# A change to a kernel

A Trainium2 kernel in raw Bass. Each change is traced through the code before it is run; then its result is given, and at the end why.

## The inputs

The reference program's inputs, by name, type and shape:

~~~text
x: float32 [6250, 64]
src: int32 [206250]
dst: int32 [206250]
edge_attr_48: float32 [206250, 48]
edge_type_3: int32 [206250]
L0_gnn_u: float32 [1, 16]
L0_gnn_W1: float32 [112, 256]
L0_gnn_b1: float32 [256]
L0_gnn_W2: float32 [256, 64]
L0_gnn_b2: float32 [64]
L1_gnn_W: float32 [128, 64]
L1_gnn_b: float32 [64]
L2_gnn_W_att: float32 [64, 512]
L2_gnn_att_src: float32 [8, 64]
L2_gnn_att_dst: float32 [8, 64]
L2_gnn_bias_att: float32 [64]
L2_gnn_W1: float32 [64, 128]
L2_gnn_b1: float32 [128]
L2_gnn_W2: float32 [128, 64]
L2_gnn_b2: float32 [64]
L2_gnn_ln1_g: float32 [64]
L2_gnn_ln1_b: float32 [64]
L2_gnn_ln2_g: float32 [64]
L2_gnn_ln2_b: float32 [64]
L3_gnn_W_rel: float32 [3, 64, 64]
L3_gnn_W_self: float32 [64, 64]
L3_gnn_b_self: float32 [64]
~~~

## The kernel

This version passes the check below. Parts that the changes do not touch are left out, as marked.

~~~python
import concourse.bass as bass
from concourse import mybir
from contextlib import ExitStack
f32, i32, bf16 = mybir.dt.float32, mybir.dt.int32, mybir.dt.bfloat16
ALU = mybir.AluOpType
ACT = mybir.ActivationFunctionType
X = mybir.AxisListType.X
P = 128
D = 64
FE = 48
HEADS = 8
HD = HEADS * D
HALF = 26
NACC = 4
JB = 7
BD = 16
GROUP = 4
QUAD = 8
RING = 6
SPLITS = 3
WORDS = SPLITS * HEADS // 2
ROW = D + 1 + WORDS
KEPT = D + 2
# ... lines 24 to 29 stand in the diff
    return [(0, a), (a, n)] if a < n else [(0, n)]
class Chain:
    KINDS = ("c", "hw", "sw") + tuple(f"side{n}{t}" for n in range(4) for t in ("", "hw"))
    UNIT = {k: 1 if k == "c" or k[-1].isdigit() else 16 for k in KINDS}
    def __init__(self, nc, ctx, name, loops=0):
        self.nc, self.ctx, self.name = nc, ctx, name
        self.loops, self.steps, self.prev = loops, [], None
    def prepare(self):
        used = {s[2] for s in self.steps} | ({"c", "pace"} if self.loops else set())
        self.sem = {k: self.ctx.enter_context(self.nc.semaphore(f"{self.name}_{k}")) for k in sorted(used)}
    def total(self):
        return {k: sum(self.UNIT[k] * n for _, _, kind, n, _ in self.steps if kind == k) for k in self.KINDS}
    def end(self):
        kind = self.steps[-1][2]
        n = self.total()[kind]
        return self.sem[kind], n * self.loops + 1 if self.loops else n
    def add(self, engine, fn, kind="c", n=1, join=False):
        self.steps.append((engine, fn, kind, n, join))
    def beside(self, engine, fn, dma=0, lane=0, join=False):
# ... lines 49 to 52 left out
    def emit(self, engine, eng, i):
        total, count = self.total(), dict.fromkeys(self.KINDS, 0)
        count["c"] = 1 if self.loops else 0
        before = "c"
        for n_step, (e, fn, kind, n, join) in enumerate(self.steps):
            if e == engine:
                if count[before]:
                    eng.wait_ge(self.sem[before], i * total[before] + count[before])
# ... lines 61 to 63 left out
                if self.loops and engine == "tensor":
                    eng.sem_inc(self.sem["pace"], 1)
                lanes = range(4) if join is True else join or (kind[4:5] if kind.startswith("side") else ())
                for k in self.KINDS[3:]:
                    if count[k] and int(k[4]) in [int(n) for n in lanes]:
                        eng.wait_ge(self.sem[k], count[k])
                done = fn(eng, i)
                if done is None:
                    eng.sem_inc(self.sem[kind], n)
                else:
                    for d in done if isinstance(done, list) else [done]:
                        d.then_inc(self.sem[kind], self.UNIT[kind])
# ... lines 76 to 79 left out
def run_lanes(chains, engine, eng):
# ... lines 81 to 87 left out
    if first.loops:
        if starts:
            for c in chains:
                eng.sem_inc(c.sem["c"], 1)
# ... lines 92 to 99 left out
def build(nc, x, src, dst, edge_attr, edge_type, w0a, b0a, w0b, b0b, w1, b1, watt, att_s, att_d, batt, wf1, bf1, wf2,
          bf2, g1, be1, g2, be2, w3, b3, out):
    N, E = x.shape[0], src.shape[0]
    T = -(-E // (P * 2 * HALF)) * 2 * HALF
    EP = P * T
    J = -(-(N + 1) // (P * JB)) * JB
    NP = P * J
    HI = NP // P
# ... lines 108 to 118 left out
    KW4 = -(-(EP // P + NP // BN) // P)
# ... lines 120 to 146 left out
    with top:
        def sb(name, shape, dt=f32, ctx=top):
            return ctx.enter_context(nc.sbuf_tensor(name, shape, dt))
        def sem(name, into=None):
            if into is None:
                return top.enter_context(nc.semaphore(name))
            into.append(nc.alloc_semaphore(name))
            return into[-1]
# ... lines 155 to 157 left out
        banks = top.enter_context(nc.psum_tensor("banks", [P, 8, 512], f32))
        ps = [banks[:, b, :] for b in range(8)]
        xs = sb("x_nodes", [P, J, D])
        hs = sb("h_nodes", [P, J, D])
        st = sb("node_stat", [P, J])
# ... lines 163 to 165 left out
        ident = sb("ident", [P, P])
        iota = sb("iota_row", [P, P])
# ... lines 168 to 175 left out
        idx = [sb(f"idx{h}", [P, HALF], i32) for h in range(2)]
        mask = [sb(f"mask{h}", [P, HALF]) for h in range(2)]
        def bc(ap, shape):
            return ap.to_broadcast(shape)
        def normalise(ch, dst_t, src_t, tmp, relu=True, gain=None, shift=None):
# ... lines 181 to 228 left out
        def tiles(bank, n, w=D):
# ... lines 230 to 234 left out
        src0, src0f = srcs[:, 0:T + HALF].bitcast(i32), srcs[:, T + HALF:2 * (T + HALF)]
        digits = sb("dst_digits", [P, 2 * T], f32, quads)
# ... lines 237 to 241 left out
        hist = sb("hist", [P, P], f32, l0)
# ... lines 243 to 245 left out
        zero = sb("zero", [P, 1024], f32, l0)
# ... lines 247 to 262 left out
        ch = chain("setup")
# ... lines 264 to 313 left out
        V = "vector"
# ... lines 315 to 322 left out
        ch.add(V, lambda e, i: e.tensor_scalar(dtmp[:, :], dst_i[:, :], 7, None, ALU.logical_shift_right))
        ch.add(V, lambda e, i: e.tensor_copy(dhi[:, :], dtmp[:, :]))
        ch.add(V, lambda e, i: e.tensor_tensor(prevf[:, :], edge_f[:, 1:2], edge_f[:, 2:3], ALU.is_equal))
        ch.add(V, lambda e, i: e.scalar_tensor_tensor(linkf[:, :], edge_f[:, 1:2], 1.0, prevf[:, :], ALU.add,
                                                      ALU.mult))
        ch.add(V, lambda e, i: e.tensor_scalar(linkf[:, :], linkf[:, :], -1.0, None, ALU.add))
        ch.add(V, lambda e, i: e.tensor_scalar(link[:, :, :], link[:, :, :], linkf[:, 0:1], None, ALU.is_equal),
# ... lines 330 to 344 stand in the diff
        num8 = sb("block_pieces", [P, HEADS], f32, nd)
        one8 = sb("ones_8", [P, HEADS], f32, nd)
        NC4 = P // BN
        cnt4 = sb("quad_edges", [P, NC4], f32, nd)
        num4_i = sb("quad_pieces_i", [P, NC4], i32, nd)
        num4 = sb("quad_pieces", [P, NC4], f32, nd)
        pad4 = sb("quad_padding", [P, NC4], f32, nd)
# ... lines 352 to 356 left out
        hot_lo = flat[:, 0:NC4 * P // 2].bitcast(bf16).rearrange("p (c k) -> p c k", k=P)
        hot_hi = flat[:, NC4 * P // 2:NC4 * (P // 2 + KW4)].bitcast(bf16).rearrange("p (n c k) -> p n c k", n=2, k=KW4)
        ones4 = sb("ones_row", [P, P], f32, nd)
        cum4 = sb("quad_counts", [P, 2, P], f32, nd)
        keep4 = sb("quad_keep_f", [P, P], f32, nd)
        base42 = sb("quad_count_base", [P, 2], f32, nd)
        k4 = sb("quad_number", [P, KW4], f32, nd)
# ... lines 364 to 370 stand in the diff
                                                  start=True, stop=True))
        tail0.add(V, lambda e, i: e.tensor_copy(before[0:HI, :], ps[5][0:HI, 0:1]))
        tail0.add(V, lambda e, i: e.tensor_scalar(cum[0:HI, :], cum[0:HI, :], before[0:HI, 0:1], None, ALU.add))
        tail0.add("sync", lambda e, i: [e.dma_start(end_d.rearrange("(a b) -> a b", b=P), cum[0:HI, :]),
                                        e.dma_start(cnt_d.rearrange("(a b) -> a b", b=P), hist[0:HI, :])], "hw", 2)
        tail0.add("sync", lambda e, i: [e.dma_start(endf[:, :], end_d.rearrange("(p j) -> p j", j=J)),
                                        e.dma_start(degf[:, :], cnt_d.rearrange("(p j) -> p j", j=J))], "hw", 2)
# ... lines 378 to 417 left out
        def quad_rows(e, i):
            e.reciprocal(rdeg[:, :], rdeg[:, :])
            e.scalar_tensor_tensor(node4[0:HI, :].rearrange("p (b d) -> p b d", d=BN),
                                   bc(thru4[0:HI, :].unsqueeze(2), [HI, NC4, BN]), float(BN),
                                   bc(iota[0:HI, 0:BN].unsqueeze(1), [HI, NC4, BN]), ALU.mult, ALU.add)
            return e.tensor_copy(thru4_i[0:HI, 0, :], thru4[0:HI, :])
        tail0.add(V, quad_rows)
        def quad_digits(e, i):
            e.tensor_scalar(thru4_i[0:HI, 1, :], thru4_i[0:HI, 0, :], 7, None, ALU.logical_shift_right)
            return e.tensor_scalar(thru4_i[0:HI, 2, :], thru4_i[0:HI, 0, :], P - 1, None, ALU.bitwise_and)
# ... lines 428 to 436 stand in the diff
                                                  bc(pad4[0:HI, :].unsqueeze(2), [HI, NC4, KW4]), ALU.mult))
# ... lines 438 to 451 stand in the diff
        tail0.add("tensor", lambda e, i: e.matmul(ps[4][0:KW4, 0:2], upper[0:KW4, 0:KW4], cum4[0:KW4, :, P - 1],
                                                  start=True, stop=True))
        tail0.add(V, lambda e, i: e.tensor_copy(base42[0:KW4, :], ps[4][0:KW4, 0:2]))
        def quad_totals(e, i):
            for n in range(2):
                last = e.tensor_scalar(cum4[0:KW4, n, :], cum4[0:KW4, n, :], base42[0:KW4, n:n + 1], None, ALU.add)
# ... lines 458 to 472 left out
        tail0.add("sync", lambda e, i: [e.dma_start(row_d.rearrange("(a b) -> a b", b=P), node4[0:HI, :]),
                                        e.dma_start(keep_d.rearrange("(a b) -> a b", b=P), keep4[0:KW4, :])], "hw", 2)
        tail0.add("sync", lambda e, i: e.dma_start(row4_f[:, :], row_d.rearrange("(p j) -> p j", j=J)), "hw")
        tail0.add(V, lambda e, i: e.tensor_scalar(row4_i[:, :], row4_f[:, :], -float(BN), None, ALU.add))
        normalise(tail0, hs, xs, part)
        tail0.add(V, lambda e, i: e.tensor_copy(both[:, :, 0:D], hs[:, :, :]))
        tail0.prepare()
# ... lines 480 to 500 stand in the diff
                def _(e):
                    def load(i, h, last=False):
                        e.wait_ge(s_pack, i * 2 + h + 1)
                        t0 = (i * 2 + h) * HALF
                        if last:
                            e.dma_start(attr[h][:, HALF - 1, :], zero[:, 0:FE]).then_inc(s_tail, 16)
# ... lines 507 to 510 left out
                        else:
                            e.dma_start(attr[h][:, :, :], attr_v[:, bass.ds(t0, HALF), :]).then_inc(s_attr[h], 16)
                    if LOOPS > 1:
                        with e.Fori(0, LOOPS - 1) as i:
                            load(i, 0)
                            load(i, 1)
                    load(LOOPS - 1, 0)
                    load(LOOPS - 1, 1, last=True)
                    tail0.run("sync", e)
# ... lines 520 to 571 stand in the diff
                            t0 = hh * HALF
                            e.wait_ge(s_stage, hh + 1)
                            for k, (lo, hi) in enumerate(GROUPS):
                                G, n, m = hh * NG + k, hi - lo, (h + k) % 2
                                e.wait_ge(s_psrc, G + 1)
# ... lines 577 to 588 stand in the diff
                            e.scalar_tensor_tensor(tgt[:, :], sfs[h][:, :], dumprow[:, 0:1], dups[h][:, :],
                                                   ALU.subtract, ALU.mult).then_inc(s_dup, 1)
                            e.wait_ge(s_dup, hh * 3 + 2)
# ... lines 592 to 631 stand in the diff
                    e.sem_inc(s_vfree, 1)
                    e.sem_inc(s_tgt, 2)
                    for k in range(NACC):
                        e.dma_start(acc_d[k][0:1, :], zero[0:1, 0:D]).then_inc(s_add[k], 16)
                    with e.Fori(0, LOOPS) as i:
                        for h in range(2):
# ... lines 638 to 653 stand in the diff
        with ExitStack() as ctx:
            agg = sb("agg", [P, J, D], f32, ctx)
            w0a_s = sb("w0a", [D + FE, 256], f32, ctx)
            w0b_s = sb("w0b", [P, 2, D], f32, ctx)
            b0a_s = sb("b0a", [P, 2], f32, ctx)
            b0b_s = sb("b0b", [P, D], f32, ctx)
            V = "vector"
# ... lines 661 to 666 left out
                e.dma_start(b0a_s[:, :], b0a), e.dma_start(b0b_s[:, :], b0b.partition_broadcast(P))], "hw", NACC + 4)
            def windows(e, i):
                for w in range(KW4):
                    for t, d in ((src_w4, srcp_d), (dst_w4, dstp_d)):
                        e.indirect_dma_start(t[:, w * P:(w + 1) * P], None, d.rearrange("(a b) -> a b", b=P),
                                             bass.IndirectOffsetOnAxis(ap=first4_i[:, w:w + 1], axis=1))\
                         .then_inc(s_win4[w // 5], 16)
# ... lines 674 to 680 stand in the diff
            ch.add(V, lambda e, i: e.tensor_tensor(xs[:, :, :], xs[:, :, :], bc(b0b_s[:, :].unsqueeze(1), [P, J, D]),
                                                   ALU.add))
            def mlp0(lp, k, lo, n, pb):
                step = sb(f"both_step{k}", [P, n, D + FE], f32, ctx)
                ct = sb(f"both_t{k}", [D + FE, n * P], f32, ctx)
                ht = sb(f"hidden_t{k}", [P, 2, n * P], f32, ctx)
                lp.add(V, lambda e, i: e.tensor_copy(step[:, :, :], both[:, bass.ds(i * JB + lo, n), :]))
# ... lines 688 to 716 left out
        def edge_pass(name, table, index, gbuf):
            LP = T // (2 * HALF)
            s_rows = [sem(f"{name}_rows{h}") for h in range(2)]
            s_st = [sem(f"{name}_store{h}") for h in range(2)]
            s_idx, s_pace, s_step, s_run = (sem(f"{name}_{n}") for n in ("staged", "pace", "step", "run"))
            with nc.Block() as block:
                @block.scalar
                def _(e):
                    with e.Fori(0, LP) as i:
                        for h in range(2):
                            hh = i * 2 + h
                            e.wait_ge(s_run, hh + 1)
                            e.copy(idx[h][:, :], index[:, bass.ds(hh * HALF, HALF)])
                            e.copy(mask[h][:, :], same[:, bass.ds(hh * HALF, HALF)]).then_inc(s_idx, 1)
                @block.gpsimd
                def _(e):
                    with e.Fori(0, LP) as i:
                        for h in range(2):
                            hh = i * 2 + h
                            e.wait_ge(s_idx, hh + 1)
                            e.sem_inc(s_pace, 1)
# ... lines 738 to 742 left out
                def _(e):
                    e.sem_inc(s_run, 2)
# ... lines 745 to 750 left out
                    with e.Fori(0, LP) as i:
                        for h in range(2):
                            hh = i * 2 + h
                            e.wait_ge(s_idx, hh + 1)
# ... lines 755 to 758 left out
                            e.wait_ge(s_step, (hh + 1) * HALF + 1)
                            e.sem_inc(s_run, 1)
                @block.sync
                def _(e):
# ... lines 763 to 766 left out
                    with e.Fori(0, LP) as i:
                        for h in range(2):
                            hh = i * 2 + h
                            e.wait_ge(s_run, hh + 3)
# ... lines 771 to 774 left out
        def collect(ch, res, table, tail, w, stores=()):
# ... lines 776 to 795 left out
        with ExitStack() as ctx:
# ... lines 797 to 817 left out
            (s_ld, s_cols, s_split, s_unp, s_wt, s_code, s_hot, s_built, s_evac, s_prod, s_scan, s_post, s_postc, s_zero) = (
                sem(f"quad_{n}", retired4) for n in (
                    "loads", "columns", "parts", "unpacked", "window_t", "codes", "onehots", "built", "evacuated",
                    "product", "scanned", "post", "post_copied", "zeroed"))
            s_st4 = [sem(f"quad_stored{k}", retired4) for k in range(2)]
# ... lines 823 to 834 left out
            with nc.Block() as block:
                @block.sync
                def _(e):
# ... lines 838 to 841 left out
                    for k in range(2):
                        e.sem_inc(s_st4[k], 16)
# ... lines 844 to 849 left out
                    for k in range(2):
                        e.wait_ge(s_st4[k], 16 * (KW4 + 1))
# ... lines 852 to 856 left out
                def _(e):
                    e.memset(sums[1][:, :, HP - 1], 0.0).then_inc(s_scan, 1)
                    e.tensor_copy(fold[0:D, :], ident[0:D, 0:D]).then_inc(s_zero, 1)
                    e.tensor_copy(fold[D:P, :], ident[D:P, D:P]).then_inc(s_zero, 1)
# ... lines 861 to 863 left out
                    def unpack(w):
# ... lines 865 to 867 left out
                        e.tensor_scalar(w_node[:, :], dst_w4[:, k], base4[:, b], None, ALU.subtract).then_inc(s_unp, 1)
                        e.tensor_scalar(w_i[:, 0, :], src_w4[:, k], P - 1, None, ALU.bitwise_and).then_inc(s_unp, 1)
                        e.tensor_scalar(w_i[:, 1, :], src_w4[:, k], 7, None, ALU.logical_shift_right).then_inc(s_unp, 1)
# ... lines 871 to 889 left out
                    def hots(i, s, q):
# ... lines 891 to 897 left out
                        last.then_inc(s_hot, 1)
# ... lines 899 to 934 left out
                def _(e):
                    e.sem_inc(s_evac, 2)
                    e.sem_inc(s_postc, 1)
# ... lines 938 to 960 left out
                    def post(i, s):
                        e.wait_ge(s_post, 2 * i + s + 1)
                        e.wait_ge(s_st4[s], 16 * i)
                        e.copy(outs[s][0:HP, :], ps[6][0:HP, 0:BN * D]).then_inc(s_postc, 1)
# ... lines 965 to 975 left out
                def _(e):
                    e.sem_inc(s_built, HOTS)
                    e.sem_inc(s_wt, 1)
                    e.sem_inc(s_post, 2)
# ... lines 980 to 986 left out
                    def build(i, s, q):
                        g = (2 * i + s) * NQD + q
                        e.wait_ge(s_hot, g + 1)
# ... lines 990 to 1082 left out
        s_rel = [sem(f"relations_stored{k}") for k in range(2)]
        def start_stores(e, sems, n):
            for s in sems:
                e.sem_inc(s, 16 * n)
# ... lines 1087 to 1100 left out
        with ExitStack() as ctx:
# ... lines 1102 to 1135 left out
            TG = [(j, min(j + 4, J)) for j in range(0, J, 4)]
            LB = 512 // (2 * HEADS)
            (s_w, s_att, s_wlog, s_tr, s_ht, s_log, s_asd, s_pk, s_hx, s_const, s_thru, s_rows, s_cnt, s_idx,
             s_f, s_wt, s_out, s_lf, s_lt, s_lout, s_kl, s_kls, s_fresh, s_sel) = (sem(f"l2p_{n}", used) for n in (
# ... lines 1140 to 1143 left out
            s_win = [sem(f"l2p_windows{k}", used) for k in range(KW // 4)]
            s_lwin = [sem(f"l2p_logit_windows{k}", used) for k in range(KW // 4)]
            s_split = sem("l2p_logit_parts", used)
            s_log2, s_lg = sem("l2p_logits_in_psum", used), sem("l2p_logits_copied", used)
# ... lines 1148 to 1153 left out
            with nc.Block() as block:
# ... lines 1155 to 1173 left out
                def _(e):
# ... lines 1175 to 1185 left out
                    for w in range(KW):
                        e.indirect_dma_start(src_w[:, w, :], None, srcp_d.rearrange("(a b) -> a b", b=P),
                                             bass.IndirectOffsetOnAxis(ap=start_i[:, w:w + 1], axis=1)).then_inc(s_win[w // 4], 16)
                        e.indirect_dma_start(dst_w[:, w, :], None, dstp_d.rearrange("(a b) -> a b", b=P),
                                             bass.IndirectOffsetOnAxis(ap=start_i[:, w:w + 1], axis=1)).then_inc(s_win[w // 4], 16)
                    e.wait_ge(s_asd, 16)
                    for w in range(KW):
                        e.indirect_dma_start(log_w[:, w, :, :].rearrange("p d a -> p (d a)"), None,
                                             asd_d.rearrange("(b d) a -> b (d a)", d=BD),
                                             bass.IndirectOffsetOnAxis(ap=blk_i[:, w:w + 1], axis=0)).then_inc(s_lwin[w // 4], 16)
                @block.tensor
                def _(e):
# ... lines 1198 to 1203 left out
                    def turn(k):
                        lo, hi = TG[k]
# ... lines 1206 to 1210 left out
                    def logits(k):
                        lo, hi = TG[k]
# ... lines 1213 to 1224 left out
                    for w in range(KW):
# ... lines 1226 to 1231 left out
                        e.transpose(ps[w % 2][:, 3 * P:4 * P], bc(blk[:, w:w + 1], [P, P]), ident[:, :]).then_inc(s_wt, 1)
                    for w in range(KW):
# ... lines 1234 to 1239 left out
                        e.transpose(ps[2 + w % 2][:, P:2 * P], es_f[w % 2][:, :, :].rearrange("p d a -> p (d a)"),
                                    ident[:, :]).then_inc(s_lt, 1)
                @block.scalar
                def _(e):
                    e.copy(pk[:, :, 0:D], hs[:, :, :]).then_inc(s_pk, 1)
                    for k, (lo, hi) in enumerate(TG):
# ... lines 1246 to 1248 left out
                        e.copy(ht[k % 2][:, 0:(hi - lo) * P], ps[2 + k % 2][0:D, 0:(hi - lo) * P]).then_inc(s_ht, 1)
                    e.wait_ge(s_fresh, 2)
                    for w in range(KW):
                        e.wait_ge(s_lt, w + 1)
                        e.copy(att_dst[:, w * P:(w + 1) * P], ps[2 + w % 2][:, 0:P]).then_inc(s_lout, 1)
                        e.copy(self_logit[:, w * P:(w + 1) * P], ps[2 + w % 2][:, P:2 * P]).then_inc(s_lout, 1)
                @block.vector
                def _(e):
# ... lines 1257 to 1273 left out
                    e.tensor_scalar(blk16[:, :], blk[:, :], float(BD), None, ALU.mult).then_inc(s_cnt, 1)
                    e.tensor_scalar(blk_i[:, :], blk[:, :], float(NB - 1), None, ALU.min).then_inc(s_cnt, 1)
                    e.scalar_tensor_tensor(skip[:, :], kidx[:, :], float(P), skip[:, :], ALU.mult,
                                           ALU.subtract).then_inc(s_cnt, 1)
                    e.wait_ge(s_cnt, 2 * KW + 3)
                    e.tensor_scalar(start_i[:, :], skip[:, :], float(EP), None, ALU.min).then_inc(s_idx, 1)
# ... lines 1280 to 1291 left out
                    e.sem_inc(s_log, 1)
                    parts = pk[:, :, D + 1:ROW].bitcast(bf16)
                    for n in range(SPLITS):
                        part = parts[:, :, n * HEADS:(n + 1) * HEADS]
# ... lines 1296 to 1298 left out
                        e.tensor_copy(part, left).then_inc(s_split, 1)
                        e.wait_ge(s_split, 2 * n + 1)
                        if n < SPLITS - 1:
                            e.tensor_tensor(rest[:, :, :], left, part, ALU.subtract).then_inc(s_split, 1)
                    e.sem_inc(s_pk, 2)
# ... lines 1304 to 1306 left out
                    for r in range(GROUP):
                        e.tensor_scalar(eqh[r][:, :], heads, prow[:, 0, r:r + 1], None, ALU.is_equal).then_inc(s_sel, 1)
# ... lines 1309 to 1315 left out
                    for r in range(GROUP):
                        e.scalar_tensor_tensor(eqd[r][:, :], digit[1], prow[:, SPLITS + 1, r:r + 1], eqd[r][:, :],
                                               ALU.is_equal, ALU.add).then_inc(s_sel, 1)
                    e.wait_ge(s_sel, (SPLITS + 2) * GROUP)
# ... lines 1320 to 1360 left out
        with ExitStack() as ctx:
# ... lines 1362 to 1370 left out
            part = [sb(f"piece_part_{u}", [P, W1, 1 + QUAD], f32, ctx) for u in range(2)]
# ... lines 1372 to 1375 left out
            s_got = [sem(f"l2_rows{u}") for u in range(RING)]
            s_kept = [sem(f"l2_kept_stored{u}") for u in range(RING)]
            (s_slot, s_pace, s_neq, s_as, s_tag, s_tagc, s_y, s_small, s_wrap, s_exp, s_turn, s_prob, s_sum, s_part, s_carry,
             s_run, s_out) = (sem(f"l2_{n}") for n in (
# ... lines 1380 to 1399 left out
            with nc.Block() as block:
                @block.gpsimd
                def _(e):
                    with e.Fori(0, ROUNDS) as i:
                        for u in range(RING):
                            j = i * RING + u
                            e.wait_ge(s_slot, j + 1)
                            e.wait_ge(s_sum, j + 1)
                            e.sem_inc(s_pace, 1)
# ... lines 1409 to 1413 left out
                def _(e):
                    e.sem_inc(s_exp, 2)
                    e.sem_inc(s_prob, 1)
                    e.sem_inc(s_tagc, 1)
                    e.sem_inc(s_part, 1)
                    e.sem_inc(s_out, 2)
                    def slot(i, u):
# ... lines 1421 to 1423 left out
                        e.copy(slots[u][:, :], slot_src[:, bass.ds(j * QUAD, QUAD)]).then_inc(s_slot, 1)
                    def logit_tags(i, u):
# ... lines 1426 to 1428 left out
                        e.copy(tags[u % 2][:, :, 0:SPLITS * HEADS], rows[u][:, :, D + 1:ROW].bitcast(bf16)).then_inc(s_as, 1)
# ... lines 1430 to 1443 left out
                    def prob_out(i, u):
                        j = i * RING + u
                        e.wait_ge(s_turn, j + 3)
                        e.wait_ge(s_sum, j + RING - 1)
                        e.copy(prob[u % 2][:, :, :], t8).then_inc(s_prob, 1)
                    def parts(i, u):
                        j = i * RING + u
                        e.wait_ge(s_sum, j + RING + 1)
# ... lines 1452 to 1454 left out
                    def run_out(i, u):
# ... lines 1456 to 1458 left out
                        e.copy(kept[u][:, :, 0:W1], acc[u % 2][:, :, 1:1 + QUAD].rearrange("p f r -> p r f")).then_inc(s_out, 1)
# ... lines 1460 to 1480 left out
                def _(e):
                    e.sem_inc(s_tag, 2)
                    e.sem_inc(s_y, 2)
                    e.sem_inc(s_turn, 2)
                    e.sem_inc(s_sum, RING)
# ... lines 1486 to 1495 left out
                    def spread(i, u):
                        j = i * RING + u
                        e.wait_ge(s_tagc, j + 2)
                        e.wait_ge(s_small, j * SMALL + 1)
                        for h in range(HALFQ):
                            for r in range(GROUP):
                                last = e.matmul(ps[1 + h][:, r * P:(r + 1) * P], pick[r][:, :], tagt[u % 2][:, h, :],
                                                start=True, stop=True)
                        last.then_inc(s_y, 1)
                    def sums(i, u):
# ... lines 1506 to 1511 left out
                        last.then_inc(s_sum, 1)
# ... lines 1513 to 1532 left out
                def _(e):
                    e.sem_inc(s_small, SMALL)
                    e.sem_inc(s_run, 2)
# ... lines 1536 to 1546 left out
                    def small(i, u, n):
# ... lines 1548 to 1574 left out
                        else:
# ... lines 1576 to 1582 left out
                            e.tensor_tensor(d[:, 1:1 + QUAD], d[:, 1:1 + QUAD], new, ALU.subtract).then_inc(s_small, 1)
                            if u == RING - 1:
                                e.tensor_copy(best[:, 0:1], best[:, RING * QUAD:RING * QUAD + 1]).then_inc(s_wrap, 1)
                    def carry(i, u):
                        j = i * RING + u
                        e.wait_ge(s_run, j + 2)
                        e.tensor_copy(part[u % 2][:, :, 0], acc[(u + 1) % 2][:, :, QUAD]).then_inc(s_carry, 1)
# ... lines 1590 to 1713 left out
                    def add(v):
                        e.wait_ge(s_self, v + 1)
                        e.wait_ge(s_mul, v + 1)
                        e.tensor_tensor(scaled[v % 2][0:BP, :, :], scaled[v % 2][0:BP, :, :], selfm[v % 2][0:BP, :, :],
                                        ALU.add).then_inc(s_add, 1)
# ... lines 1719 to 1916 left out
~~~

## The check

Each version is built for the chip and then run in the instruction-level simulator with its race detector on. The run must end, and the outputs must be finite and agree with the reference within bounds. A version can fail by a data race, a semaphore race, a deadlock, NaN or inf, wrong values, a read of memory that it has not written, or a refusal by the build. The simulator fills memory that was never written with NaN and refuses most reads of bytes that still belong to an earlier tile. The race detector takes semaphore waits and drains, with what follows from them, as order. Queue order serves between TensorE's matmuls and transposes, except in the row-tile case below; on another engine it does not order a compute instruction's write after an earlier compute instruction's read, whatever the distance. It also counts as data races, when nothing orders them, two engines on one PSUM bank and 32-partition quadrant, reads included; two matmuls from different row tiles of one tiling mode into one bank and quadrant; and two Pool instructions in which different Q7 cores both read or both write the same 16 partitions, the cores being counted from each operand's start partition. A wait on an engine's compute instruction covers its earlier compute instructions. Most reads of SBUF or PSUM bytes last written under another tensor's name are refused, padding included.

## Change 1, to the kernel above

~~~diff
--- before.py
+++ after.py
@@ -24,6 +24,9 @@
 BIG = 1e30
 BN = 4
 HOTS = 4
+HS = 20
+NZ = HALF - HS
+ZB = 10
 LN_EPS = 1e-5
 def rows_of(n):
     a = n // 16 * 16
@@ -330,15 +333,22 @@
                join=True)
         stage(ch)
         c0.close()
-        GROUPS = [(r, min(r + 4, HALF)) for r in range(0, HALF, 4)]
+        GROUPS = [(r, min(r + 4, HS)) for r in range(0, HS, 4)]
         NG = len(GROUPS)
-        assert NG % 2
+        assert NG % 2 and 2 * HS % NACC == 0 and NZ % 2 == 0
+        W0 = FE + 1
+        ZA = -(-J // ZB)
+        ZW = [min(ZB, J - a * ZB) * W0 for a in range(ZA)]
+        HAT = ps[ZA - 1][:, 448:448 + HI]
+        assert ZW[-1] <= 448 and ZA == 5
         nd = ExitStack()
         both = sb("both", [P, J, D + FE], f32, nd)
         part = sb("part", [P, J, D], f32, nd)
         cum = sb("cum", [P, P], f32, nd)
         before = sb("before", [P, 1], f32, nd)
         endf = sb("end_f", [P, J], f32, nd)
+        cntz = sb("counted_on_pe", [P, J], f32, nd)
+        hist_t = sb("hist_by_column", [P, HI], f32, nd)
         degf = sb("deg_f", [P, J], f32, nd)
         cnt8 = sb("block_edges", [P, HEADS], f32, nd)
         num8_i = sb("block_pieces_i", [P, HEADS], i32, nd)
@@ -364,7 +374,17 @@
         skip4 = sb("quad_skip", [P, KW4], f32, nd)
         row4_f = sb("quad_row_f", [P, J], f32, nd)
         tail0 = chain("nodes0_early")
-        tail0.add(V, lambda e, i: e.memset(cum[:, :], 1.0))
+        def z_out(e, i):
+            for a in range(ZA):
+                n = ZW[a] // W0
+                z = ps[a][:, 0:ZW[a]].rearrange("p (b f) -> p b f", f=W0)
+                e.tensor_copy(both[:, a * ZB:a * ZB + n, D:D + FE], z[:, :, 0:FE])
+                e.tensor_copy(cntz[:, a * ZB:a * ZB + n], z[:, :, FE])
+            e.memset(cum[:, :], 1.0)
+            return e.tensor_copy(hist_t[:, :], HAT)
+        tail0.add(V, z_out)
+        tail0.add("tensor", lambda e, i: e.transpose(ps[5][0:HI, 0:P], hist_t[:, :], ident[:, :]))
+        tail0.add(V, lambda e, i: e.tensor_copy(hist[0:HI, :], ps[5][0:HI, 0:P]))
         tail0.add(V, lambda e, i: e.tensor_tensor_scan(cum[0:HI, :], cum[0:HI, :], hist[0:HI, :], 0.0, ALU.mult,
                                                        ALU.add))
         tail0.add("tensor", lambda e, i: e.matmul(ps[5][0:HI, 0:1], upper[0:HI, 0:HI], cum[0:HI, P - 1:P],
@@ -428,9 +448,9 @@
         tail0.add(V, quad_digits)
         tail0.add(V, lambda e, i: e.tensor_copy(thru4_f[0:HI, :, :], thru4_i[0:HI, 1:3, :]))
         def quad_hots(e, i):
-            e.tensor_tensor(hot_hi[0:HI, 0, :, :], bc(ps[6][0:HI, 0:KW4].unsqueeze(1), [HI, NC4, KW4]),
+            e.tensor_tensor(hot_hi[0:HI, 0, :, :], bc(ps[7][0:HI, 0:KW4].unsqueeze(1), [HI, NC4, KW4]),
                             bc(thru4_f[0:HI, 0, :].unsqueeze(2), [HI, NC4, KW4]), ALU.is_equal)
-            return e.tensor_tensor(hot_lo[0:HI, :, :], bc(ps[6][0:HI, 0:P].unsqueeze(1), [HI, NC4, P]),
+            return e.tensor_tensor(hot_lo[0:HI, :, :], bc(ps[7][0:HI, 0:P].unsqueeze(1), [HI, NC4, P]),
                                    bc(thru4_f[0:HI, 1, :].unsqueeze(2), [HI, NC4, P]), ALU.is_equal)
         tail0.add(V, quad_hots)
         tail0.add(V, lambda e, i: e.tensor_tensor(hot_hi[0:HI, 1, :, :], hot_hi[0:HI, 0, :, :],
@@ -438,14 +458,14 @@
         def quad_hist(e, i):
             for n in range(2):
                 for c in range(NC4):
-                    last = e.matmul(ps[5 + 2 * n][0:KW4, 0:P], hot_hi[0:HI, n, c, :], hot_lo[0:HI, c, :],
+                    last = e.matmul(ps[5 - n][0:KW4, 0:P], hot_hi[0:HI, n, c, :], hot_lo[0:HI, c, :],
                                     start=(c == 0), stop=(c == NC4 - 1))
             return last
         tail0.add("tensor", quad_hist)
         def quad_sums(e, i):
             e.tensor_scalar(keep4[0:KW4, :], ps[5][0:KW4, 0:P], -1.0, 1.0, ALU.mult, ALU.add)
             for n in range(2):
-                last = e.tensor_tensor_scan(cum4[0:KW4, n, :], ones4[0:KW4, :], ps[5 + 2 * n][0:KW4, 0:P], 0.0,
+                last = e.tensor_tensor_scan(cum4[0:KW4, n, :], ones4[0:KW4, :], ps[5 - n][0:KW4, 0:P], 0.0,
                                             ALU.mult, ALU.add)
             return last
         tail0.add(V, quad_sums)
@@ -480,21 +500,41 @@
         with ExitStack() as ctx:
             attr = [sb(f"attr{h}", [P, HALF, FE], f32, ctx) for h in range(2)]
             pack = [sb(f"attr_and_one{h}", [P, HALF, FE + 1], f32, ctx) for h in range(2)]
-            val = [sb(f"val{h}", [P, HALF, D], f32, ctx) for h in range(2)]
+            val = [sb(f"val{h}", [P, HS, D], f32, ctx) for h in range(2)]
             eq = [sb(f"eq{k}", [P, 4, P], f32, ctx) for k in range(2)]
-            sfs = [sb(f"src_tile{h}", [P, HALF], f32, ctx) for h in range(2)]
-            dups = [sb(f"dups{h}", [P, HALF], f32, ctx) for h in range(2)]
+            sfs = [sb(f"src_tile{h}", [P, HS], f32, ctx) for h in range(2)]
+            dups = [sb(f"dups{h}", [P, HS], f32, ctx) for h in range(2)]
             scr = [sb(f"scratch{k}", [P, P], f32, ctx) for k in range(8)]
-            tgt = sb("target_f", [P, HALF], f32, ctx)
+            tgt = sb("target_f", [P, HS], f32, ctx)
             ohlo = [sb(f"onehot_lo{h}", [P, HALF, P], bf16, ctx) for h in range(2)]
             ohhi = [sb(f"onehot_hi{h}", [P, HALF, HI], bf16, ctx) for h in range(2)]
+            dig = [sb(f"src_digits{h}", [P, NZ, ZA + 1], f32, ctx) for h in range(2)]
+            LOOPS = T // (2 * HALF)
+            room = [part[:, :, :].rearrange("p j f -> p (j f)"), both[:, :, :].rearrange("p j f -> p (j f)")]
+            taken = [0, 0]
+            def borrow(k, n, dt=f32):
+                w = n if dt == f32 or dt == i32 else n // 2
+                taken[k] += w
+                v = room[k][:, taken[k] - w:taken[k]]
+                return v if dt == f32 else v.bitcast(dt)
+            spread0 = [[borrow(0, ZB * W0, bf16).rearrange("p (b f) -> p b f", f=W0) for n in range(SPLITS)] for k in range(2)]
+            place0 = [borrow(0, ZA * P, bf16).rearrange("p (a c) -> p a c", c=P) for k in range(2)]
+            left0 = [borrow(0, NZ * W0).rearrange("p (r f) -> p r f", f=W0) for n in range(2)]
+            high0 = [borrow(0, NZ * W0, bf16).rearrange("p (r f) -> p r f", f=W0) for n in range(2)]
+            HH = 2 * LOOPS
+            digs = borrow(1, (HH + 1) * NZ * (ZA + 1))
+            dig_v = digs[:, 0:HH * NZ * (ZA + 1)].rearrange("p (h r c) -> p h r c", r=NZ, c=ZA + 1)
+            dig_i = borrow(1, HH * NZ, i32).rearrange("p (h r) -> p h r", r=NZ)
+            dig_p, dig_j, dig_a = (borrow(1, HH * NZ).rearrange("p (h r) -> p h r", r=NZ) for n in range(3))
+            src_z = src0f[:, 0:T].rearrange("p (h r) -> p h r", r=HALF)[:, :, HS:HALF]
             s_attr = [sem(f"l0_attr{h}") for h in range(2)]
-            s_stage, s_psrc, s_eq, s_sum, s_val, s_hot, s_hist, s_hadd, s_dup, s_tgt, s_vfree, s_acc = (
+            s_stage, s_psrc, s_eq, s_sum, s_val, s_hot, s_hist, s_dup, s_tgt, s_vfree, s_acc = (
                 sem(f"l0_{n}") for n in ("staged", "src_rows", "equal", "summed", "values", "onehots", "hist",
-                                         "hist_added", "dup", "targets", "val_free", "pace"))
+                                         "dup", "targets", "val_free", "pace"))
+            s_high, s_left, s_spread, s_z, s_dig, s_digits = (
+                sem(f"l0_{n}") for n in ("high_parts", "rests", "spread", "z_added", "digits_staged", "digits"))
             s_add = [sem(f"l0_acc{k}") for k in range(NACC)]
             s_init, s_tail, s_pack = sem("l0_init"), sem("l0_tail"), sem("l0_packed")
-            LOOPS = T // (2 * HALF)
             attr_v = edge_attr[0:P * TF, :].rearrange("(p t) f -> p t f", t=TF)
             with nc.Block() as block:
                 @block.sync
@@ -520,52 +560,117 @@
                 @block.tensor
                 def _(e):
                     e.sem_inc(s_sum, 2 * NG + 1)
+                    e.sem_inc(s_z, 2)
+                    e.sem_inc(s_hist, 1)
                     e.wait_ge(s_init, 1)
+                    for a in range(ZA):
+                        e.matmul(ps[a][:, :], ident[:, :], zero[:, 0:512], start=True, stop=False)
+                    def counts(h):
+                        for r in range(HALF):
+                            last = e.matmul(HAT, ohlo[h][:, r, :], ohhi[h][:, r, :], start=False, stop=False)
+                        last.then_inc(s_hist, 1)
                     with e.Fori(0, LOOPS) as i:
                         for h in range(2):
                             hh = i * 2 + h
                             e.wait_ge(s_stage, hh + 1)
                             def rows(k):
                                 lo, hi = GROUPS[k]
-                                e.wait_ge(s_eq, hh * NG + k + 1)
+                                e.wait_ge(s_eq, hh * NG + k + 2)
                                 for r in range(lo, hi):
-                                    last = e.transpose(ps[(h + k) % 2][:, (r - lo) * P:(r - lo + 1) * P],
+                                    last = e.transpose(ps[5][:, (r - lo) * P:(r - lo + 1) * P],
                                                        bc(sfs[h][:, r:r + 1], [P, P]), ident[:, :])
                                 last.then_inc(s_psrc, 1)
                             def sums(k):
                                 lo, hi = GROUPS[k]
                                 e.wait_ge(s_eq, hh * NG + k + 3)
-                                e.wait_ge(s_val, hh * NG + k + 1)
+                                e.wait_ge(s_val, hh * NG + k + 2)
                                 if k == 0:
                                     e.wait_ge(s_pack, hh + 3)
                                 for r in range(lo, hi):
-                                    o = ps[2 + (h + k) % 2][:, (r - lo) * D:(r - lo + 1) * D]
+                                    o = ps[6][:, (r - lo) * D:(r - lo + 1) * D]
                                     same_src = eq[(h + k) % 2][:, r - lo, :]
                                     last = e.matmul(o[:, 0:FE + 1], same_src, pack[h][:, r, :], start=True, stop=True)
                                 last.then_inc(s_sum, 1)
+                            def z_add(m):
+                                e.wait_ge(s_spread, hh * NZ + m + 2)
+                                for a in range(ZA):
+                                    for n in range(SPLITS):
+                                        last = e.matmul(ps[a][:, 0:ZW[a]], place0[m % 2][:, a, :],
+                                                        spread0[m % 2][n].rearrange("p b f -> p (b f)")[:, 0:ZW[a]],
+                                                        start=False, stop=False)
+                                last.then_inc(s_z, 1)
                             rows(0)
                             for k in range(1, NG):
                                 rows(k)
                                 sums(k - 1)
+                            e.wait_ge(s_hot, hh + 1)
+                            counts(1 - h)
                             sums(NG - 1)
-                            e.wait_ge(s_hot, hh + 1)
-                            e.wait_ge(s_hadd, hh + 1)
-                            for r in range(HALF):
-                                last = e.matmul(ps[4][0:HI, 0:P], ohhi[h][:, r, :], ohlo[h][:, r, :],
-                                                start=(r == 0), stop=(r == HALF - 1))
-                            last.then_inc(s_hist, 1)
+                            for m in range(NZ):
+                                z_add(m)
+                    e.wait_ge(s_hot, HH + 1)
+                    counts(1)
+                    for a in range(ZA):
+                        last = e.matmul(ps[a][:, :], ident[:, :], zero[:, 0:512], start=False, stop=True)
+                    last.then_inc(s_hist, 1)
                     tail0.run("tensor", e)
                 @block.vector
                 def _(e):
-                    e.memset(ps[4][:, 0:P], 0.0)
-                    e.tensor_copy(ps[6][:, 0:P], iota[:, :])
+                    e.tensor_copy(ps[7][:, 0:P], iota[:, :])
+                    e.memset(digs[:, HH * NZ * (ZA + 1):(HH + 1) * NZ * (ZA + 1)], 0.0)
+                    e.memset(ohlo[1][:, :, :], 0.0)
+                    e.memset(ohhi[1][:, :, :], 0.0)
                     for h in range(2):
                         e.memset(val[h][:, :, FE + 1:D], 0.0)
                         last = e.memset(pack[h][:, :, FE:FE + 1], 1.0)
                     last.then_inc(s_init, 1)
                     e.sem_inc(s_eq, 2)
-                    e.sem_inc(s_hist, 1)
+                    e.sem_inc(s_hot, 1)
+                    e.sem_inc(s_left, 2)
+                    e.sem_inc(s_spread, 1)
                     e.wait_ge(s_init, 1)
+                    e.tensor_scalar(dig_i, src_z, 21400.0, None, ALU.mult).then_inc(s_digits, 1)
+                    e.wait_ge(s_digits, 1)
+                    e.tensor_scalar(dig_i, dig_i, 20, None, ALU.logical_shift_right).then_inc(s_digits, 1)
+                    e.wait_ge(s_digits, 2)
+                    e.tensor_copy(dig_p, dig_i).then_inc(s_digits, 1)
+                    e.wait_ge(s_digits, 3)
+                    e.scalar_tensor_tensor(dig_j, dig_p, -float(J), src_z, ALU.mult, ALU.add).then_inc(s_digits, 1)
+                    e.wait_ge(s_digits, 4)
+                    e.tensor_scalar(dig_i, dig_j, 6554.0, None, ALU.mult).then_inc(s_digits, 1)
+                    e.wait_ge(s_digits, 5)
+                    e.tensor_scalar(dig_i, dig_i, 16, None, ALU.logical_shift_right).then_inc(s_digits, 1)
+                    e.wait_ge(s_digits, 6)
+                    e.tensor_copy(dig_a, dig_i).then_inc(s_digits, 1)
+                    e.tensor_scalar(dig_p, dig_p, 1.0, None, ALU.add).then_inc(s_digits, 1)
+                    e.wait_ge(s_digits, 8)
+                    for a in range(ZA):
+                        e.scalar_tensor_tensor(dig_v[:, :, :, a], dig_a, float(a), dig_p, ALU.is_equal, ALU.mult)
+                    e.scalar_tensor_tensor(dig_v[:, :, :, ZA], dig_a, -float(ZB), dig_j, ALU.mult, ALU.add)\
+                     .then_inc(s_digits, 1)
+                    e.wait_ge(s_digits, 9)
+                    e.tensor_scalar(dig_v[:, :, :, 0:ZA].rearrange("p h r c -> p (h r) c"),
+                                    dig_v[:, :, :, 0:ZA].rearrange("p h r c -> p (h r) c"), -1.0, None, ALU.add)\
+                     .then_inc(s_digits, 1)
+                    def rest_one(hh, h):
+                        e.wait_ge(s_high, 2 * hh + 1)
+                        e.tensor_tensor(left0[0], pack[h][:, HS:HALF, :], high0[0], ALU.subtract).then_inc(s_left, 1)
+                    def rest_two(hh, h):
+                        e.wait_ge(s_high, 2 * hh + 2)
+                        e.wait_ge(s_left, 2 * hh + 3)
+                        e.tensor_tensor(left0[1], left0[0], high0[1], ALU.subtract).then_inc(s_left, 1)
+                    def spread(hh, h, m):
+                        if m == 0:
+                            e.wait_ge(s_dig, hh + 1)
+                            e.wait_ge(s_left, 2 * hh + 4)
+                        e.wait_ge(s_z, hh * NZ + m + 1)
+                        e.tensor_tensor(place0[m % 2], bc(ps[7][:, 0:P].unsqueeze(1), [P, ZA, P]),
+                                        bc(dig[h][:, m, 0:ZA].unsqueeze(2), [P, ZA, P]), ALU.is_equal)
+                        for n, t in enumerate((pack[h][:, HS + m, :], left0[0][:, m, :], left0[1][:, m, :])):
+                            last = e.scalar_tensor_tensor(spread0[m % 2][n], bc(ps[7][:, 0:ZB].unsqueeze(2), [P, ZB, W0]),
+                                                          dig[h][:, m, ZA:ZA + 1], bc(t.unsqueeze(1), [P, ZB, W0]),
+                                                          ALU.is_equal, ALU.mult)
+                        last.then_inc(s_spread, 1)
                     with e.Fori(0, LOOPS) as i:
                         for h in range(2):
                             hh = i * 2 + h
@@ -577,12 +682,16 @@
                                 e.wait_ge(s_sum, G + 2 * NG)
                                 e.wait_ge(s_eq, G + 1)
                                 for r in range(lo, hi):
-                                    e.scalar_tensor_tensor(scr[4 * m + r - lo][:, :], ps[m][:, (r - lo) * P:(r - lo + 1) * P],
+                                    e.scalar_tensor_tensor(scr[4 * m + r - lo][:, :], ps[5][:, (r - lo) * P:(r - lo + 1) * P],
                                                            sfs[h][:, r:r + 1], lower[:, :], ALU.is_equal, ALU.mult,
                                                            accum_out=dups[h][:, r:r + 1])
-                                e.tensor_tensor(eq[m][:, 0:n, :], ps[m][:, 0:n * P].rearrange("p (r j) -> p r j", j=P),
+                                e.tensor_tensor(eq[m][:, 0:n, :], ps[5][:, 0:n * P].rearrange("p (r j) -> p r j", j=P),
                                                 bc(sfs[h][:, lo:hi].unsqueeze(2), [P, n, P]), ALU.is_equal)\
                                  .then_inc(s_eq, 1)
+                                if k == 1:
+                                    rest_one(hh, h)
+                                if k == 2:
+                                    rest_two(hh, h)
                             e.wait_ge(s_eq, (hh + 1) * NG + 2)
                             e.tensor_scalar(dups[h][:, :], dups[h][:, :], 0.0, None, ALU.is_equal).then_inc(s_dup, 1)
                             e.wait_ge(s_dup, hh * 3 + 1)
@@ -592,40 +701,53 @@
                             e.tensor_scalar(tgt[:, :], tgt[:, :], dumprow[:, 0:1], None, ALU.add).then_inc(s_dup, 1)
                             e.wait_ge(s_dup, hh * 3 + 3)
                             e.wait_ge(s_vfree, hh + 1)
-                            e.tensor_copy(idx[h][:, :], tgt[:, :]).then_inc(s_tgt, 1)
-                            e.tensor_tensor(ohlo[h][:, :, :], bc(ps[6][:, 0:P].unsqueeze(1), [P, HALF, P]),
+                            e.tensor_copy(idx[h][:, 0:HS], tgt[:, :]).then_inc(s_tgt, 1)
+                            for m in range(NZ):
+                                spread(hh, h, m)
+                            e.wait_ge(s_hist, hh + 1)
+                            e.tensor_tensor(ohlo[h][:, :, :], bc(ps[7][:, 0:P].unsqueeze(1), [P, HALF, P]),
                                             bc(dlo[:, bass.ds(t0, HALF)].unsqueeze(2), [P, HALF, P]), ALU.is_equal)
-                            e.tensor_tensor(ohhi[h][:, :, :], bc(ps[6][:, 0:HI].unsqueeze(1), [P, HALF, HI]),
+                            e.tensor_tensor(ohhi[h][:, :, :], bc(ps[7][:, 0:HI].unsqueeze(1), [P, HALF, HI]),
                                             bc(dhi[:, bass.ds(t0, HALF)].unsqueeze(2), [P, HALF, HI]),
                                             ALU.is_equal).then_inc(s_hot, 1)
-                            e.wait_ge(s_hist, hh + 1)
-                            e.tensor_tensor(hist[0:HI, :], hist[0:HI, :], ps[4][0:HI, 0:P], ALU.add)\
-                             .then_inc(s_hadd, 1)
-                    e.wait_ge(s_hist, 2 * LOOPS + 1)
-                    e.wait_ge(s_hadd, 2 * LOOPS)
-                    e.tensor_tensor(hist[0:HI, :], hist[0:HI, :], ps[4][0:HI, 0:P], ALU.add).then_inc(s_hadd, 1)
-                    e.wait_ge(s_hadd, 2 * LOOPS + 1)
+                    e.wait_ge(s_hist, 2 * LOOPS + 3)
+                    e.wait_ge(s_z, HH * NZ + 2)
+                    e.wait_ge(s_dig, HH + 1)
                     tail0.run("vector", e)
                 @block.scalar
                 def _(e):
                     e.wait_ge(s_init, 1)
                     e.sem_inc(s_val, 2)
                     e.sem_inc(s_pack, 2)
-                    e.copy(sfs[0][:, :], src0f[:, 0:HALF]).then_inc(s_stage, 1)
+                    e.copy(sfs[0][:, :], src0f[:, 0:HS]).then_inc(s_stage, 1)
+                    def digits_of(hh, h):
+                        e.wait_ge(s_spread, hh * NZ + 1)
+                        e.copy(dig[1 - h][:, :, :], digs[:, bass.ds((hh + 1) * NZ * (ZA + 1), NZ * (ZA + 1))]
+                               .rearrange("p (r c) -> p r c", c=ZA + 1)).then_inc(s_dig, 1)
+                    e.wait_ge(s_digits, 10)
+                    e.copy(dig[0][:, :, :], digs[:, 0:NZ * (ZA + 1)].rearrange("p (r c) -> p r c", c=ZA + 1)).then_inc(s_dig, 1)
                     with e.Fori(0, LOOPS) as i:
                         for h in range(2):
                             hh = i * 2 + h
                             e.wait_ge(s_tgt, hh + 2)
-                            e.copy(sfs[1 - h][:, :], src0f[:, bass.ds((hh + 1) * HALF, HALF)]).then_inc(s_stage, 1)
+                            e.copy(sfs[1 - h][:, :], src0f[:, bass.ds((hh + 1) * HALF, HS)]).then_inc(s_stage, 1)
                             e.wait_ge(s_attr[h], (i + 1) * 16)
                             e.copy(pack[h][:, :, 0:FE], attr[h][:, :, :]).then_inc(s_pack, 1)
+                            e.wait_ge(s_pack, hh + 3)
+                            e.wait_ge(s_left, 2 * hh + 1)
+                            e.copy(high0[0], pack[h][:, HS:HALF, :]).then_inc(s_high, 1)
                             e.wait_ge(s_vfree, hh + 1)
                             for k, (lo, hi) in enumerate(GROUPS):
                                 n = hi - lo
                                 e.wait_ge(s_sum, hh * NG + k + 1 + 2 * NG + 1)
                                 e.copy(val[h][:, lo:hi, 0:FE + 1],
-                                       ps[2 + (h + k) % 2][:, 0:n * D].rearrange("p (u f) -> p u f", f=D)[:, :, 0:FE + 1])\
+                                       ps[6][:, 0:n * D].rearrange("p (u f) -> p u f", f=D)[:, :, 0:FE + 1])\
                                  .then_inc(s_val, 1)
+                                if k == 0:
+                                    e.wait_ge(s_left, 2 * hh + 3)
+                                    e.copy(high0[1], left0[0]).then_inc(s_high, 1)
+                                if k == 1:
+                                    digits_of(hh, h)
                     tail0.run("scalar", e)
                 @block.gpsimd
                 def _(e):
@@ -638,16 +760,16 @@
                             hh = i * 2 + h
                             e.wait_ge(s_tgt, hh + 3)
                             e.wait_ge(s_val, (hh + 1) * NG + 2)
-                            for r in range(HALF):
-                                q, k = divmod(h * HALF + r, NACC)
-                                e.wait_ge(s_add[k], (i * (2 * HALF // NACC) + q) * 16 + 16)
+                            for r in range(HS):
+                                q, k = divmod(h * HS + r, NACC)
+                                e.wait_ge(s_add[k], (i * (2 * HS // NACC) + q) * 16 + 16)
                                 e.sem_inc(s_acc, 1)
                                 e.indirect_dma_start(acc_d[k], bass.IndirectOffsetOnAxis(ap=idx[h][:, r:r + 1], axis=0),
                                                      val[h][:, r, :], None, compute_op=ALU.add).then_inc(s_add[k], 16)
                                 if r == NACC - 1:
                                     e.sem_inc(s_vfree, 1)
                     for k in range(NACC):
-                        e.wait_ge(s_add[k], 16 * (LOOPS * (2 * HALF // NACC) + 1))
+                        e.wait_ge(s_add[k], 16 * (LOOPS * (2 * HS // NACC) + 1))
         src_w4, dst_w4 = srcs[:, 0:KP4].bitcast(i32), digits[:, 0:KP4].bitcast(i32)
         retired4 = []
         s_win4 = [sem(f"quad_windows{w}", retired4) for w in range(KW4 // 5)]
@@ -674,7 +796,9 @@
             ch.beside("gpsimd", windows)
             for t in more:
                 ch.add(V, lambda e, i, t=t: e.tensor_tensor(agg[:, :, :], agg[:, :, :], t[:, :, :], ALU.add))
-            ch.add(V, lambda e, i: e.tensor_scalar(st[:, :], agg[:, :, FE], 1.0, None, ALU.max))
+            ch.add(V, lambda e, i: e.tensor_tensor(agg[:, :, 0:FE], agg[:, :, 0:FE], both[:, :, D:D + FE], ALU.add))
+            ch.add(V, lambda e, i: e.tensor_tensor(cntz[:, :], cntz[:, :], agg[:, :, FE], ALU.add))
+            ch.add(V, lambda e, i: e.tensor_scalar(st[:, :], cntz[:, :], 1.0, None, ALU.max))
             ch.add(V, lambda e, i: e.reciprocal(st[:, :], st[:, :]))
             ch.add(V, lambda e, i: e.tensor_tensor(both[:, :, D:D + FE], agg[:, :, 0:FE],
                                                    bc(st[:, :].unsqueeze(2), [P, J, FE]), ALU.mult))
~~~

### Trace

**1. Inventory, in diff order.**
- Constants: HS=20, NZ=6, ZB=10.
- GROUPS cover HS rows (NG=5). ZA column groups, widths ZW, and HAT in a PSUM bank are added, with `cntz` and `hist_t` in `nd`.
- The head of `tail0` gains `z_out`, a transpose into bank 5 and a copy to `hist`.
- Iota moves from bank 6 to bank 7. `quad_hist` uses banks 5 and 4 instead of 5 and 7.
- `val`, `sfs`, `dups`, `tgt` shrink. `dig` is new, and views are borrowed from `part` and `both`. Six semaphores are added and `s_hadd` goes.
- Tensor: banks 0-4 accumulate, 5 takes transposes, 6 takes sums; `counts` and `z_add` are new.
- Vector: digit arithmetic, rests, spreads, later one-hots.
- Scalar: digit staging and high parts. Pool: HS scatters per half.
- `agg` gains the PE sums.

**2. Shapes.** The 21400/2^20 constant fits J=49, so HI=49, W0=49, ZA=5 and ZW=[490,490,490,490,441]. HAT occupies columns 448:497 of bank 4, clear of 0:441. Every output fits one 512-column bank.

**3. Do the borrowed views fit?** `part` has 49*64=3136 words. It lends 6*245 + 2*320 + 2*294 + 2*147 = 2992. `both` has 5488. It lends (HH+1)*36 + 4*6*HH, and HH=62 gives 2268+1488=3756. Both fit, and the bytes keep one tensor name each.

**4. Digit arithmetic.** For s=49p the product is p*2^20+24p. Above 2^24 the fp32 rounding is at most 4, far under 24p. For s=49p+48 the fraction stays below 1. The second division gives 10*6554=65540 → 1 and 48*6554=314592 → 4. Each in-place write follows a `s_digits` wait (3 before `dig_i` is reused, 4 before `dig_p` is incremented), and nine is waited before the final subtraction. Match gives p, mismatch gives -1.

**5. Bank 5.** `rows(k)` waits `s_eq >= hh*NG+k+2`. Starting from 2, that is every earlier group's vector read. The vector waits `s_psrc >= G+1`. At G=0, 1 and 5 the tensor write and vector reads alternate. Does a cycle form? rows1 needs eq0; eq1 needs psrc1 and no sum; eq2 needs sums0, which stands before rows2's successors on the queue and needs only eq0. None forms.

**6. Bank 6 and eq.** `sums` waits `s_val >= G+2`, so all G earlier scalar copies are done; scalar waits for this sum itself (G+12 from a start of 11). The vector's `s_sum >= G+10` means groups through G-2 are summed, exactly the last user of `eq[m]`, since NG is odd.

**7. PE accumulation.** Each of banks 0-4 gets a full 512-column zero matmul with start=True after `s_init`, and later ones use start=False. The Trainium skill's PSUM page says such matmuls add where the bit is set, so HAT and the sums share bank 4 safely. No other engine touches these banks before the final waits.

**8. One-hot buffers.** At hh=0 tensor runs `counts(1)` on `ohlo[1]`, `ohhi[1]`; both were memset before the instruction that raises `s_init`, which tensor waited. At hh=1, `s_hot >= 2` gives half 0's pair. Vector rewrites half h only at `s_hist >= hh+1`, after iteration hh-1 ran `counts(h)`. Total: 1 + HH + 1 + 1 = HH+3, the number waited. The last `counts(1)` waits HH+1 hots.

**9. Spread and place.** `s_z` starts at 2, and the wait hh*NZ+m+1 covers the add two steps back, the last reader of slot m%2. Tensor waits `hh*NZ+m+2` from a start of 1, this spread. At the end HH*NZ+2 is met.

**10. Rests: can `left0[0]` be overwritten while an old spread reads it?** Vector queue order does not close that. `rest_one` follows a `s_psrc` wait for this half; tensor issued those rows after `z_add(5)`, which waited for every spread of the previous half. The scalar reader of `left0[0]` precedes the `s_high >= 2*hh+1` increment. `high0[0]` is rewritten at `s_left >= 2*hh+1`, after the previous `rest_one`; `high0[1]` at 2*hh+3, after the previous `rest_two`. These close.

**11. Dig and pack.** `digits_of` waits `s_spread >= hh*NZ+1`, all earlier spreads, before writing `dig[1-h]`. Spread waits `s_dig >= hh+1`. The last copy takes the zeroed tail of `digs`. Pack for hh+2 follows `s_tgt >= hh+4`, an instruction after half hh's spreads. `tgt` is rewritten after rows that follow all earlier spreads, thus after the idx copy.

**12. Wait cycle over scalar.** Its `s_left >= 2*hh+3` needs `rest_one` after eq1; eq1 needs psrc1, and `high0[0]` was issued earlier. Eq2 needs sums0, not val1. No cycle.

**13. Pool.** 2*HS/NACC=10. At h=1, r=0 gives q=5, k=0. Four waits cover all prior scatters before `s_vfree`. The final value 16*(LOOPS*10+1) matches initial 16 plus ten per loop.

**14. Tail.** `z_out` runs after `s_hist`, `s_z` and `s_dig` at their totals, so the borrowed bytes are idle. HAT is [lo,hi]; its transpose gives `hist[0:HI,:]`. The chain separates bank 5's write, read and next matmul. Each new vector op has one tensor input from PSUM and writes SBUF. `both[:, :, D:]` must survive until `agg` adds it; `both[:, :, 0:D]` is disjoint. The lines defining `flat`, used by `hot_lo` and `hot_hi`, are left out; these need NC4*(64+KW4) words, 2848 at KW4=25, which would fit in `part`. No verdict can rest on that line.

**15. Sums.** Three bf16 parts rebuild each fp32 value; the count comes through column FE. `cntz` adds `agg[:, :, FE]` before the maximum. Rows 20..25 go only through the PE, rows 0..19 only through scatters, so no edge counts twice.

**16. Weighing.** No fault is found in printed lines. The riskiest access is the rewrite of `left0[0]` in `part`, closed by `s_psrc` behind `e.wait_ge(s_spread, hh * NZ + m + 2)`. Remaining doubt: where `flat` lies, unseen uses of banks 6 and 7, and five more semaphores. A pass is the forecast.

Verdict before the run: it passes the check (chance of passing: 77 in 100).

### Result

The version passed the check. It also gave the right result on a Trainium2 chip.

## Why change 1 passed

A near version failed with a data race:

~~~text
PsumBankConflict: PSUM bank conflict (core 0): PE WRITE(banks) and the earlier Activation READ(banks) both use PSUM bank 6, partitions 0-31, and nothing orders them: the earlier instruction is Activation instruction #638 and engine PE is only synchronized with Activation instructions through #637.
Prior Instruction I-1377 : ACT TensorCopy wait:S[l0_summed]>=R[Activation_tmp_1374] out=[dt.float32@val1_set+1024:[[1280, 128], [64, 4], [1, 49]]] in=[dt.float32@banks_set+3072:[[4096, 128], [64, 4], [1, 49]]]  update:S[l0_values]++1
[cut]
~~~

From that version to this one:

~~~diff
--- before.py
+++ after.py
@@ -459,5 +459,5 @@
             for n in range(2):
                 for c in range(NC4):
-                    last = e.matmul(ps[5 + n][0:KW4, 0:P], hot_hi[0:HI, n, c, :], hot_lo[0:HI, c, :],
+                    last = e.matmul(ps[5 - n][0:KW4, 0:P], hot_hi[0:HI, n, c, :], hot_lo[0:HI, c, :],
                                     start=(c == 0), stop=(c == NC4 - 1))
             return last
@@ -466,5 +466,5 @@
             e.tensor_scalar(keep4[0:KW4, :], ps[5][0:KW4, 0:P], -1.0, 1.0, ALU.mult, ALU.add)
             for n in range(2):
-                last = e.tensor_tensor_scan(cum4[0:KW4, n, :], ones4[0:KW4, :], ps[5 + n][0:KW4, 0:P], 0.0,
+                last = e.tensor_tensor_scan(cum4[0:KW4, n, :], ones4[0:KW4, :], ps[5 - n][0:KW4, 0:P], 0.0,
                                             ALU.mult, ALU.add)
             return last
~~~

The exposed place is the second product of `quad_hist`. Inside the loop, bank 6 alternates safely: `e.wait_ge(s_val, hh * NG + k + 2)` lets a sum write only after every earlier scalar copy. On the last group that wait reaches `HH * NG + 1`, while the final copy raises `s_val` to `HH * NG + 2`. The printed tensor and vector waits before the tail do not ask for that value.

The near version wrote `ps[5 + n]`, so n=1 reused bank 6. Its message names that last copy, Activation #638, reading `banks` at +3072 into `val1` at +1024 (row 16, the last group), with PE synchronized only through #637. The rule comes from the message and the check: two engines on one bank and quadrant need order, reads included.

Here `ps[5 - n]` sends n=1 to bank 4. Its last earlier reader in the printed lines is the vector engine in `z_out` (`HAT`, and the sums at a=4). `tail0` places the transpose, the `hist` copy and later steps after it, and each tensor step waits on the chain. Bank 5's vector readers are covered the same way. Before `z_out`, `e.wait_ge(s_hist, 2 * LOOPS + 3)` covers the closing PE matmuls on banks 0 to 4.

The trace in hindsight. The forecast was right, but the trace missed the deciding hazard. Step 6 proves bank 6 safe between groups and stops short of its final scalar copy; step 14 follows bank 5 through the tail but never bank 4, the choice that avoids bank 6. Step 16 ranks `left0[0]` as riskiest.

One clause of step 5 is false: `sums(0)` does not need "only eq0". It also waits for `s_pack >= hh + 3` and `s_val >= hh * NG + 2`, the pack copy and all scalar copies of the earlier halves. Those are scalar steps that do not wait for this half's eq2, so the conclusion that no cycle forms stands. The recounted sums hold: 2992 and 3756 words, `HH+3`, `G+12`, ten scatters per loop.

The place of `flat` in step 14 rests on left-out lines. The message's [1, 49] is `FE + 1` and says nothing of J; J=49 is supported by the code, where `ZA == 5` and a J that is a multiple of 7 leave 42 or 49, and 21400/2^20 is close to 1/49. The pass settles the doubts about `flat`, the semaphore count and unseen uses of banks 6 and 7 for this build and input.

To carry over. When tail code reuses a PSUM bank that a pipelined loop filled, check that the writing engine has waited for the loop's last reader on another engine; a wait at the loop's own write covers only the reads before it.
